# A change to a kernel

A Trainium2 kernel in raw Bass. Each change is traced through the code before it is run; then its result is given, and at the end why.

## The inputs

The reference program's inputs, by name, type and shape:

~~~text
L0_attn_hidden_states: float32 [4, 256, 512]
L0_attn_Wq: float32 [512, 512]
L0_attn_Wk: float32 [128, 512]
L0_attn_Wv: float32 [128, 512]
L0_attn_Wo: float32 [512, 512]
L0_ffn_w_gate: float32 [8, 170, 64]
L0_ffn_w_up: float32 [8, 170, 64]
L0_ffn_w_down: float32 [8, 64, 170]
L1_attn_Wq: float32 [512, 512]
L1_attn_Wk: float32 [512, 512]
L1_attn_Wv: float32 [512, 512]
L1_attn_Wo: float32 [512, 512]
L1_ffn_qweight: int32 [64, 512]
L1_ffn_qzeros: int32 [4, 64]
L1_ffn_scales: float16 [4, 512]
L1_ffn_g_idx: int32 [512]
L1_ffn_bias: float16 [512]
L2_attn_Wq: float32 [512, 512]
L2_attn_Wk: float32 [512, 128]
L2_attn_Wv: float32 [512, 128]
L2_attn_Wo: float32 [512, 512]
L2_ffn_w1: float32 [1792, 512]
L2_ffn_w1_scale: float32 [14, 4]
L2_ffn_w3: float32 [1792, 512]
L2_ffn_w3_scale: float32 [14, 4]
L2_ffn_w2: float32 [512, 1792]
L2_ffn_w2_scale: float32 [4, 14]
L3_attn_Wq: float32 [512, 512]
L3_attn_Wk: float32 [512, 128]
L3_attn_Wv: float32 [512, 128]
L3_attn_Wo: float32 [512, 512]
L3_ffn_U1: float32 [512, 128]
L3_ffn_V1: float32 [128, 2752]
L3_ffn_U2: float32 [1376, 128]
L3_ffn_V2: float32 [128, 512]
L3_ffn_b1: float32 [2752]
L3_ffn_b2: float32 [512]
~~~

## The kernel

This version passes the check below. Parts that the changes do not touch are left out, as marked.

~~~python
from contextlib import ExitStack
import concourse.bass as bass
import numpy as np
from concourse import mybir
F32 = mybir.dt.float32
F32R = mybir.dt.float32r
BF16 = mybir.dt.bfloat16
F16 = mybir.dt.float16
I32 = mybir.dt.int32
ALU = mybir.AluOpType
ACT = mybir.ActivationFunctionType
AX = mybir.AxisListType
# ... lines 13 to 46 left out
def octonion_table():
# ... lines 48 to 57 left out
    which = np.abs(s).argmax(axis=0)
    sign = np.take_along_axis(s, which[None], axis=0)[0]
    return which, sign
# ... lines 61 to 116 left out
        self.sem = ctx.enter_context(nc.semaphore(name))
        self.per_layer = per_layer
    def at(self, layer, n):
        return self.sem, sum(self.per_layer[:layer]) + n
# ... lines 121 to 147 left out
def program(nc, a, out):
    ctx = ExitStack()
    with ctx:
# ... lines 151 to 155 left out
        def place(name, shape, dt, at=None):
# ... lines 157 to 169 left out
        def place_both(name, shape, at=None):
# ... lines 171 to 175 left out
        ident = place("ident", [P, P], F32)
        ident_r = place("ident_r", [P, P], F32R)
# ... lines 178 to 215 left out
        at = [WA]
# ... lines 217 to 289 left out
        at = [R]
        W0_whole, W0 = zip(place_both("Wgate0", [P, KC, HC0 * P], at), place_both("Wup0", [P, KC, HC0 * P], at),
                           place_both("Wdown0", [P, HC0, D], at))
        absum = place("absum", [P, 3], F32, at)
# ... lines 294 to 297 left out
        at = [WP]
# ... lines 299 to 305 left out
        at = [from_xT_lo]
# ... lines 307 to 312 left out
        at = [from_xT_lo + 8192]
# ... lines 314 to 324 left out
        at = [from_zq]
        W1h = [place(f"W1h{i}", [P, D], F16, at) for i in range(2)]
        assert at[0] == from_xT_lo + 16384
        at = [R + after_first]
# ... lines 329 to 331 left out
        at = [names["ctxT0_hi"][0]]
        tanh1 = [place(f"tanh1_{i}", [P, D], F32, at) for i in range(2)]
        at = [R + 102496]
# ... lines 335 to 346 left out
        at = [WB]
# ... lines 348 to 358 left out
        at = [R + 10240]
        PT_lo.append(place("PT_lo1", [P, 512], F32R, at))
        at = [R]
# ... lines 362 to 365 left out
        at = [from_xT_hi]
        ZT_hi, ZT_lo = ([place(f"ZT_{n}{i}", [P, 512], F32R, at) for i in range(2)] for n in ("hi", "lo"))
        silu3 = [place(f"silu3_{i}", [P, D], F32, at) for i in range(2)]
        assert at[0] <= from_xT_lo
        at = [from_xT_lo]
        half3 = [place(f"half3_{i}", [P, 512], F32, at) for i in range(2)]
        splits3 = [("U1", slice(None)), ("U2", slice(None)), ("V2", slice(None)),
                   ("V1", slice(0, 4)), ("V1", slice(4, 8)), ("V1", slice(8, HC3))]
        def part3(W, i):
            name, chunks = splits3[i]
            return W[name][:, :, chunks, :] if name == "V1" else W[name][:]
        B = Banks(nc, ctx)
        x_in = [sem(f"x_loaded{i}") for i in range(SEQS)]
        ident_in = sem("identity_loaded")
        signs_in = sem("signs_loaded")
        const_in = sem("constants_loaded")
        qkv_in = [[sem(f"wqkv_loaded{l}_{i}") for i in range(2)] for l in range(LAYERS)]
        wo_in = sem("wo_loaded")
        ffn_in = [sem(f"ffn_weights_loaded{i}") for i in range(3)]
        ffn1_in = sem("ffn1_weights_loaded")
        bias1_in = sem("bias1_loaded")
        ffn3_in = [sem("ffn3_low_rank_loaded"), sem("ffn3_wide_loaded"), sem("bias2_loaded")]
        scales2_in = sem("block_scales_loaded")
        w2_in = [sem(f"ffn2_chunk_loaded{i}") for i in range(W2BUFS)]
        m_rows = [sem(f"max_rows_placed{i}") for i in range(2)]
        out_done = sem("output_stored")
        def mark(name, per_layer):
            return Mark(nc, ctx, name, per_layer)
        ones_set = mark("ones_set", [3, 0, 0, 0])
        mask_set = mark("mask_set", [3, 0, 0, 0])
        ln_stat = mark("row_stats", [TILES] * 4)
        ln_mom = mark("row_moments", [TILES] * 4)
        ln_var = mark("row_variance", [SEQS] * 4)
        ln_rstd = mark("row_rstd", [SEQS] * 4)
# ... lines 400 to 406 stand in the diff
        padding_set = mark("padding_set", [2, 0, 0, 0])
        tern_ready = mark("ternary_ready", [len(pieces0), 0, 0, 0])
        deq = mark("dequant_steps", [0, 12 + 2 * KC, 0, 0])
        deq_done = mark("dequantised", [0, KC, 0, 0])
        w_scaled = mark("weights_scaled", [0, 0, 2 * HC2, 0])
        w_high = mark("weights_high", [0, 0, 2 * HC2, len(splits3)])
        w_low = mark("weights_low", [0, 0, 2 * HC2, len(splits3)])
        h_high = mark("hidden_high", [2 * HC0, 0, 2 * HC2, 2 * HC3])
        h_low = mark("hidden_low", [2 * HC0, 0, 2 * HC2, 2 * HC3])
        h_used = mark("hidden_used", [2 * (HC0 - 1), 0, 2 * (HC2 - 1), 2 * (HC3 - 1)])
        pz_high = mark("low_rank_high", [0, 0, 0, 4])
        x1_high = mark("x1_high", [0, TILES, 0, 0])
        x1_low = mark("x1_low", [0, TILES, 0, 0])
        gated = mark("output_rows_gated", [0, 0, 0, TILES])
        tanh_done = mark("tanh_done", [0, TILES, CHUNKS2_EARLY, CHUNKS3_EARLY])
        b1_halved = mark("b1_halved", [0, 0, 0, 1])
        gate_formed = mark("gate_formed", [0, 0, 0, CHUNKS3_EARLY])
        bias_set = mark("bias2_parts", [0, 0, 0, 3])
        wqkv_high = mark("wqkv_high", [KC, 0, KC, KC])
        wo_high = mark("wo_high", [KC, 0, KC, KC])
        wqkv_low = mark("wqkv_low", [KC, 0, KC, KC])
        wo_low = mark("wo_low", [KC, 0, KC, KC])
        ctx_scaled = mark("context_scaled", [8 * SEQS] * 4)
        values_turned = mark("weighed_values_turned", [8 * SEQS] * 4)
        ctx_turned = mark("context_turned", [4 * SEQS] * 4)
        ctx_high = mark("context_high", [4 * SEQS, 0, 4 * SEQS, 4 * SEQS])
        ctx_low = mark("context_low", [4 * SEQS, 0, 4 * SEQS, 4 * SEQS])
        rope_part = mark("rope_parts", [48, 0, 48, 48])
        rope_done = mark("rope_done", [16, 0, 16, 16])
        HI = 2
        stack_hi = mark("stack_hi", [16 * HI] * 4)
        stack_lo = mark("stack_lo", [32] * 4)
# ... lines 439 to 462 left out
            return l, gi + 1
        def pair(r, q):
            n = 2 * UNITS
            return 2 * r + q // n, q % n
        block = ctx.enter_context(nc.Block())
        @block.tensor
        def _(pe):
            mm = nc.tensor.matmul
            passed = {}
            def claim(key, bank, n=1):
                ps, earlier = B.claim(key, bank, n)
                for emptied, value in earlier:
                    if passed.get(emptied, 0) < value:
                        pe.wait_ge(emptied, value)
                        passed[emptied] = value
                return ps
            def transposes(l, tiles, banks):
                for t in tiles:
                    key = ("xT", l, t)
                    ps = claim(key, banks[t % len(banks)])
                    pe.wait_ge(*xn_ready.at(l, t + 1))
                    for c in range(KC):
                        ins = nc.tensor.transpose(ps[:, c * P:(c + 1) * P], xn[t][:, c * P:(c + 1) * P], ident[:])
                    ins.then_inc(B.fills(key), 1)
            def gate_up(l, e, bank):
                for which in range(2):
                    half_chunk(l, e, which, bank)
            def half_chunk(l, e, which, bank):
                n, j = divmod(e, HIDDEN_CHUNKS[l])
                tok = slice(n * 512, (n + 1) * 512)
                if which == 0:
                    if l != 3 and j == 0:
# ... lines 495 to 501 stand in the diff
                        pe.wait_ge(*w_low.at(2, e + 1))
                    if l == 3 and j == 0:
# ... lines 504 to 509 stand in the diff
                for c in range(KC):
                    hi, lo = xT_hi[:, c, tok], xT_lo[:, c, tok]
                    if l == 0:
                        w = W0[which][:, c, j * P:(j + 1) * P]
                        terms += [(w, hi), (w, lo)]
                    if l == 2:
                        w = W2_hi[e % W2BUFS][:, KC * which + c, :]
                        terms += [(w, hi), (w, lo), (W2_lo[e % W2BUFS][:, KC * which + c, :], hi)]
                if l == 3:
                    w = W3_hi["V1"][:, which, j, :]
                    terms = [(w, PT_hi[n][:]), (w, PT_lo[n][:]), (W3_lo["V1"][:, which, j, :], PT_hi[n][:])]
                for c, (lh, rh) in enumerate(terms):
                    ins = mm(ps[:], lh, rh, start=(c == 0), stop=(c == len(terms) - 1))
                ins.then_inc(B.fills(key), 1)
            def down(l, e):
                C = HIDDEN_CHUNKS[l]
                n, j = divmod(e, C)
                pe.wait_ge(*h_low.at(l, e + 1))
                if l == 0 and n == 0:
                    pe.wait_ge(*tern_ready.at(0, need_down[j]))
                if l == 3 and e == 0:
                    pe.wait_ge(*w_low.at(3, 2))
                hh, hl = h_hi[l][e % HBUFS[l]], h_lo[l][e % HBUFS[l]]
                for t in range(4) if l != 3 else range(1):
                    tok = slice(t * P, (t + 1) * P)
                    if l == 3:
                        key, bank = ("low2", n), 5 - n
                        w = W3_hi["U2"][:, j, :]
                        terms = [(w, hh[:]), (w, hl[:]), (W3_lo["U2"][:, j, :], hh[:])]
                    else:
                        key, bank = ("out", l, 4 * n + t), 4 + t
                    if l == 0:
                        w = W0[2][:, j, :]
                        terms = [(hh[:, tok], w), (hl[:, tok], w)]
                    if l == 2:
                        w, wl = (y[e % W2BUFS][:, 2 * KC:3 * KC, :].rearrange("p n o -> p (n o)") for y in (W2_hi, W2_lo))
                        terms = [(hh[:, tok], w), (hh[:, tok], wl), (hl[:, tok], w)]
                    if j == 0:
                        claim(key, bank)
                    for c, (lh, rh) in enumerate(terms):
                        ins = mm(B.tensor(key), lh, rh, start=(j == 0 and c == 0), stop=(j == C - 1 and c == len(terms) - 1))
                    if j == C - 1:
                        ins.then_inc(B.fills(key), 1)
                if j != C - 1:
                    ins.then_inc(h_used.sem, 1)
# ... lines 555 to 561 stand in the diff
                ps = claim(key, QKV_BANK)
                for t in range(4 * n, 4 * n + 4):
                    pe.wait_ge(*B.emptied(("xT", 3, t)))
                pe.wait_ge(*w_low.at(3, 1))
                tok = slice(n * 512, (n + 1) * 512)
                for c in range(KC):
                    terms = [(W3_hi["U1"], xT_hi), (W3_hi["U1"], xT_lo), (W3_lo["U1"], xT_hi)]
                    for k, (w, xs) in enumerate(terms):
                        ins = mm(ps[:], w[:, c, :], xs[:, c, tok], start=(c == 0 and k == 0), stop=(c == KC - 1 and k == 2))
                ins.then_inc(B.fills(key), 1)
            def low_rank_out(n):
                pe.wait_ge(*B.emptied(("low2", n)))
                pe.wait_ge(*w_low.at(3, 3))
                pe.wait_ge(*bias_set.at(3, 3))
                for t in range(4 * n, 4 * n + 4):
                    tok = slice((t % 4) * P, (t % 4 + 1) * P)
                    zh, zl = ZT_hi[n][:, tok], ZT_lo[n][:, tok]
                    key = ("out", 3, t)
                    ps = claim(key, 6 + t % 2)
                    mm(ps[:], zh, W3_hi["V2"][:], start=True, stop=False)
                    mm(ps[:], zh, W3_lo["V2"][:], start=False, stop=False)
                    mm(ps[:], zl, W3_hi["V2"][:], start=False, stop=False)
                    mm(ps[:], ones_row[:], b2_hi[:], start=False, stop=False)
                    mm(ps[:], ones_row[:], b2_lo[:], start=False, stop=True).then_inc(B.fills(key), 1)
            def group_values(c):
                if c == 0:
                    pe.wait_ge(*deq.at(1, 12))
                for which, src in ((0, zf), (1, sf)):
                    key = ("group", c, which)
                    ps = claim(key, which)
                    mm(ps[:], onehot[:, c * P:(c + 1) * P], src[:], start=True, stop=True).then_inc(B.fills(key), 1)
            def tile1(t, bank):
                key = ("out", 1, t)
# ... lines 595 to 603 left out
            def project(l, u, tau, bank):
# ... lines 605 to 610 left out
                if u == 0 and tau == 0:
                    pe.wait_ge(*mask_set.at(0, 3))
# ... lines 613 to 631 left out
            def turn_queries(l, u, half, bank):
                for tau in range(2):
# ... lines 634 to 639 left out
                    for p in range(4):
                        ins = nc.tensor.transpose(ps[:, p * P:(p + 1) * P].bitcast(F32R),
                                                  A[l].qstack[tau][:, 8 * half + 2 * p:8 * half + 2 * p + 2, :]
                                                  .rearrange("p h s -> p (h s)"), ident_r[:])
                    ins.then_inc(B.fills(key), 1)
            def turn_keys(l, u, half, bank, banks=1):
# ... lines 646 to 651 left out
                for tau in range(2):
                    for p in range(n):
                        ins = nc.tensor.transpose(ps[:, tau, p * P:(p + 1) * P].bitcast(F32R),
                                                  A[l].kstack[tau][:, n * half + p, :, :].rearrange("p h s -> p (h s)"),
                                                  ident_r[:])
# ... lines 657 to 681 left out
            def turn_max(l, u, bank=None):
# ... lines 683 to 685 left out
                for qb in range(2):
                    ins = nc.tensor.transpose(ps[0:UH, qb * P:(qb + 1) * P], A[l].negmax[u % 2][:, qb, :], ident[:])
# ... lines 688 to 744 left out
            def slot(r, G):
# ... lines 746 to 762 left out
                if r == 0 and (U, g) in PART2_SLOTS:
                    e, which = PART2_SLOTS[U, g]
                    half_chunk(2, e, which, 0)
# ... lines 766 to 792 left out
            def ffn0():
                C = 2 * HC0
                for e in range(C):
# ... lines 796 to 799 left out
                    if e == 1:
                        weight_sum(2)
# ... lines 802 to 897 left out
                low_rank_out(1)
            pe.wait_ge(ident_in, 16)
            transposes(0, range(4), banks=(4, 5, 6, 7))
            weight_sum(0)
            weight_sum(1)
            ffn0()
            for G in range(RUN * GROUPS):
                slot(0, G)
            ffn2()
            for G in range(RUN * GROUPS):
                slot(1, G)
            ffn3()
        @block.scalar
        def _(act):
            copy = ACT.Copy
            def empty(key, dst, src, func=copy, **kw):
                act.wait_ge(*B.filled(key))
                return nc.scalar.activation(dst, src, func, **kw)
            def split3(i):
                act.wait_ge(ffn3_in[0 if i < 3 else 1], 16 * LOADS3[0 if i < 3 else 1])
                nc.scalar.activation(part3(W3_hi, i), part3(W3_whole, i), copy).then_inc(w_high.sem, 1)
                if i == 0:
                    nc.scalar.activation(b1_half[:], b1[:, 0, :], copy, scale=0.5).then_inc(b1_halved.sem, 1)
            def transposes(l, tiles):
                for t in tiles:
                    key = ("xT", l, t)
                    act.wait_ge(*B.filled(key))
                    ps = B.tensor(key).rearrange("p (c t) -> p c t", c=KC)
                    tok = slice(t * P, (t + 1) * P)
                    if l == 1:
                        nc.scalar.activation(xT_whole[:, :, tok], ps, copy).then_inc(B.empties(key), 1)
                    else:
                        nc.scalar.activation(xT_hi[:, :, tok], ps, copy).then_inc(xT_high.sem, 1)
# ... lines 931 to 937 stand in the diff
                nc.scalar.activation(w, w, ACT.Identity, bias=rounder[:, 0:1],
                                     scale=tinv[:, min(i, 2):min(i, 2) + 1]).then_inc(tern_rounded.sem, 1)
            def weights_high(e):
                act.wait_ge(*w_scaled.at(2, e + 1))
                nc.scalar.activation(W2_hi[e % W2BUFS][:], W2_whole[e % W2BUFS][:], copy).then_inc(w_high.sem, 1)
            def gate_silu(l, e):
                n, j = divmod(e, HIDDEN_CHUNKS[l])
                key = ("gate", l, n, j)
                act.wait_ge(*B.filled(key))
                if e >= 2:
                    act.wait_ge(*B.emptied(("up", l) + divmod(e - 2, HIDDEN_CHUNKS[l])))
                kw = {}
                if l == 0:
                    kw = {"scale": tscale[:, 0:1]}
                if l == 3:
                    kw = {"bias": b1[:, 0, j:j + 1]}
                nc.scalar.activation(silu[l][e % 2][:], B.tensor(key), ACT.Silu, **kw).then_inc(B.empties(key), 1)
            def hidden(l, e):
                gate_silu(l, e)
                if l != 3:
                    hidden_high(l, e)
                elif e > 0:
                    hidden_high(l, e - 1)
            def hidden_high(l, e):
                act.wait_ge(*B.emptied(("up", l) + divmod(e, HIDDEN_CHUNKS[l])))
                nc.scalar.activation(h_hi[l][e % HBUFS[l]][:], h_whole[l][e % HBUFS[l]][:], copy).then_inc(h_high.sem, 1)
            def gate_tanh(l, e):
                n, j = divmod(e, HIDDEN_CHUNKS[l])
                key = ("gate", l, n, j)
                act.wait_ge(*B.filled(key))
                if e >= 2:
                    act.wait_ge(*B.emptied(("up", l) + divmod(e - 2, HIDDEN_CHUNKS[l])))
# ... lines 970 to 996 left out
            def split_tile1(t):
# ... lines 998 to 1002 left out
                nc.scalar.activation(x1_hi[t % 2][:], xT_whole[:, :, t * P:(t + 1) * P], copy).then_inc(x1_high.sem, 1)
            def wqkv_high_part(l, p):
# ... lines 1005 to 1007 left out
                nc.scalar.activation(hi, whole, copy).then_inc(wqkv_high.sem, 1)
            def wo_high_part(l, c):
# ... lines 1010 to 1012 left out
                nc.scalar.activation(hi, whole, copy).then_inc(wo_high.sem, 1)
            def low_rank_high(key, dst):
                act.wait_ge(*B.filled(key))
                nc.scalar.activation(dst, B.tensor(key), copy).then_inc(pz_high.sem, 1)
            def ffn0():
                C = 2 * HC0
                for e in range(C):
                    if e + 2 < HC0 + LAG[0]:
                        for m, j in pieces0[after_step[e + 1]:after_step[e + 2]]:
# ... lines 1022 to 1106 left out
            def bias2_high():
                act.wait_ge(ffn3_in[2], 16)
                nc.scalar.activation(b2_hi[:], b2_whole[:], copy).then_inc(bias_set.sem, 1)
            def take_projection(l, u, tau):
# ... lines 1111 to 1120 left out
                ins = nc.scalar.activation(A[l].qk[i % 2][:, 0:nqk, :], ps[:, 0:nqk * HD].rearrange("p (h d) -> p h d", d=HD), copy)
                if GQA[l]:
                    nc.scalar.activation(A[l].V[u % 4][:, tau, 0:4, 0:HD], ps[:, 320:384].rearrange("p (h d) -> p h d", d=HD),
                                         copy).then_inc(B.empties(key), 1)
                else:
# ... lines 1126 to 1128 left out
                    nc.scalar.activation(A[l].V[u % 4][:, tau, :, 0:HD],
                                         B.tensor(key)[:, 0:256].rearrange("p (h d) -> p h d", d=HD),
                                         copy).then_inc(B.empties(key), 1)
            def stack_high(l, u, tau):
# ... lines 1133 to 1146 left out
                nc.scalar.activation(dst, src[:, 0:UH, :].unsqueeze(2).to_broadcast([P, UH, 2, HD]), copy).then_inc(stack_hi.sem, 1)
                nc.scalar.activation(ks[:, :, 0:32].rearrange("p n (s d) -> p n s d", d=SPLIT),
                                     src[:, UH:UH + n, :].unsqueeze(2).to_broadcast([P, n, 2, HD]), copy).then_inc(stack_hi.sem, 1)
            def take_stacks(l, u, half):
                for tau in range(2):
                    key = ("qT", l, u, tau, half)
                    act.wait_ge(*B.filled(key))
                    nc.scalar.activation(A[l].qT[u % 2][:, 4 * half:4 * half + 4, tau * P:(tau + 1) * P],
                                         B.tensor(key).rearrange("p (a t) -> p a t", a=4), copy).then_inc(B.empties(key), 1)
            def take_key_stacks(l, u, half):
                if GQA[l]:
                    key = ("kT", l, u, half)
                    act.wait_ge(*B.filled(key))
                    nc.scalar.activation(A[l].kT[u % 2][:, A[l].key_step * half, :], B.tensor(key)[:, 0:SEQ],
                                         copy).then_inc(B.empties(key), 1)
# ... lines 1162 to 1173 left out
            def take_pv(r, G):
# ... lines 1175 to 1179 left out
                nc.scalar.activation(A[l].pv[gi % 2][:], B.tensor(key)[:, 0:SEQ], copy).then_inc(B.empties(key), 1)
            def context_high(r, q):
                l, qi = pair(r, q)
                if GQA[l]:
                    act.wait_ge(*ctx_turned.at(l, qi + 1))
                    nc.scalar.activation(ctx_hi[r][:, q % RING, :], ctx_whole[r][:, q % RING, :], copy).then_inc(ctx_high.sem, 1)
            def slot(r, G):
# ... lines 1187 to 1198 left out
                    stack_high(*unit(r, U + 2), g)
                if g % 2 == 1 and U + 3 < RUN:
                    take_projection(*unit(r, U + 3), g // 2)
                if r == 0 and (U, g) in SPLIT1_SLOTS:
                    split_tile1(SPLIT1_SLOTS[U, g])
                if r == 0 and (U, g) in WEIGHTS2_SLOTS:
                    weights_high(WEIGHTS2_SLOTS[U, g])
                if r == 0 and (U, g) in HIDDEN2_SLOTS:
                    gate_tanh(2, HIDDEN2_SLOTS[U, g])
                    hidden_high(2, HIDDEN2_SLOTS[U, g])
                if U == 1:
                    wo_high_part(2 * r, g)
                if r == 1 and (U, g) in LOW3_SLOTS:
                    n = LOW3_SLOTS[U, g]
                    low_rank_high(("low", n), PT_hi[n][:])
                if r == 1 and (U, g) in CHUNK3_SLOTS:
                    gate_tanh(3, CHUNK3_SLOTS[U, g])
                    if CHUNK3_SLOTS[U, g] > 0:
                        hidden_high(3, CHUNK3_SLOTS[U, g] - 1)
                if tile_turned(U, g) is not None:
                    transposes(2 * r + 1, (tile_turned(U, g),))
                if r == 0 and (U, g) in TILE1_SLOTS:
                    out_tile(1, TILE1_SLOTS[U, g])
                if r == 0 and (U, g) in TURN2_SLOTS:
                    transposes(2, (TURN2_SLOTS[U, g],))
                if G >= 1:
                    take_pv(r, G - 1)
                if r == 1 and U == 2:
                    wqkv_high_part(3, g)
                if r == 1:
                    for c in WO3_SLOTS.get((U, g), ()):
                        wo_high_part(3, c)
# ... lines 1231 to 1241 stand in the diff
                slot(0, G)
            ffn2()
            for G in range(RUN * GROUPS):
                slot(1, G)
            ffn3()
        @block.vector
        def _(dve):
            v = nc.vector
            def row_statistics(l, b, tiles=(0, 1)):
                for t in [2 * b + tau for tau in tiles]:
                    if l == 0:
                        dve.wait_ge(x_in[b], 16)
                    else:
                        dve.wait_ge(*x_done.at(l - 1, t + 1))
                    v.bn_stats(stats[:, t, :], x[:, t, :]).then_inc(ln_stat.sem, 1)
                if tiles[-1] == 0:
                    return
                for t in (2 * b, 2 * b + 1):
                    dve.wait_ge(*ln_stat.at(l, t + 1))
                    v.bn_aggr(moments[:, t, :], stats[:, t, :]).then_inc(ln_mom.sem, 1)
                dve.wait_ge(*ln_mom.at(l, 2 * b + 2))
                v.tensor_scalar(vareps[:, 2 * b:2 * b + 2], moments[:, 2 * b:2 * b + 2, 1], EPS, None,
                                ALU.add).then_inc(ln_var.sem, 1)
            def transposed_low(l, t):
                key = ("xT", l, t)
                tok = slice(t * P, (t + 1) * P)
                if l == 2 and t == 0:
                    dve.wait_ge(*B.filled(("out", 1, TILES - 1)))
                dve.wait_ge(*xT_high.at(l, t + 1))
                v.tensor_tensor(xT_lo[:, :, tok], B.tensor(key).rearrange("p (c t) -> p c t", c=KC),
                                xT_hi[:, :, tok].bitcast(F32), ALU.subtract).then_inc(B.empties(key), 1)
            def scale_rows(l, b):
                dve.wait_ge(*ln_rstd.at(l, b + 1))
                for t in (2 * b, 2 * b + 1):
                    dst, src = xn[t][:], x[:, t, :]
                    if l == 1:
                        dst = xn[t][:].rearrange("p (s r) -> p r s", s=8)
                        src = x[:, t, :].rearrange("p (r s) -> p r s", s=8)
                    v.tensor_scalar(dst, src, moments[:, t, 0:1], rstd[:, t:t + 1], ALU.subtract,
                                    ALU.mult).then_inc(xn_ready.sem, 1)
            def weight_mean(m):
                key = ("wsum", m)
                dve.wait_ge(*B.filled(key))
                copies = 1 if m == 2 else 2
                ins = v.tensor_scalar(tscale[:, m:m + 1], B.tensor(key)[:, 0:1], 1.0 / (copies * HID0 * D // OCT), None, ALU.mult)
                ins.then_inc(B.empties(key), 1)
                dve.wait_ge(*B.emptied(key))
                v.reciprocal(tinv[:, m:m + 1], tscale[:, m:m + 1]).then_inc(inverse_mean.sem, 1)
            def weight_sum(m):
                dve.wait_ge(ffn_in[m], 16)
                W = compact0[m][:] if m < 2 else W0_whole[2][:, :, 0:D // OCT]
                v.tensor_reduce(absum[:, m:m + 1], W, AX.XY, ALU.add,
                                apply_absolute_value=True).then_inc(abs_summed.sem, 1)
            def clip_source(i):
# ... lines 1296 to 1301 stand in the diff
                        clip_source(2 + k)
                for m, k in pieces0[i0:i1]:
                    dve.wait_ge(*tern_clipped.at(0, m + 1 if m < 2 else 3 + k))
                    if m == 2:
                        w = ternary_source(2 + k)
                        v.scalar_tensor_tensor(W0[2][:, k, :].rearrange("p (k o) -> p k o", k=OCT), w, ROUND,
                                               sign_hid[:, k, :].unsqueeze(2).to_broadcast(list(w.shape)),
                                               ALU.subtract, ALU.mult).then_inc(tern_ready.sem, 1)
                        continue
                    for c in range(KC):
                        j = 2 * (c ^ k)
                        dst = W0[m][:, c, 2 * k * WIDTH0:(2 * k + 2) * WIDTH0].rearrange("p (k o) -> p k o", k=2)
                        ins = v.scalar_tensor_tensor(dst, compact0[m][:, j:j + 2, :], ROUND,
                                                     sign_in[:, c, 2 * k:2 * k + 2].unsqueeze(2).to_broadcast([P, 2, WIDTH0]),
                                                     ALU.subtract, ALU.mult)
                    ins.then_inc(tern_ready.sem, 1)
            def unpack(part):
                def words(c):
                    for half in range(2):
                        r = slice(64 * half, 64 * half + 64)
                        v.tensor_scalar(W1n[r, c, :], W1q[r, :], 4 * (2 * c + half), 15,
                                        ALU.logical_shift_right, ALU.bitwise_and).then_inc(deq.sem, 1)
                if part == 0:
                    dve.wait_ge(ffn1_in, 16 * LOADS1)
                    for s in range(8):
                        v.tensor_scalar(zn[:, :, s], zq[:], 4 * s, 15, ALU.logical_shift_right,
                                        ALU.bitwise_and).then_inc(deq.sem, 1)
                if 1 <= part <= 2:
                    words(2 * part - 2)
                    words(2 * part - 1)
                if part == 3:
                    dve.wait_ge(*deq.at(1, 8 + 2 * KC))
                    v.tensor_scalar(zf[:], zn[:].rearrange("g c s -> g (c s)"), 1.0, None, ALU.add).then_inc(deq.sem, 1)
# ... lines 1335 to 1391 left out
                    v.scalar_tensor_tensor(t, t, 1.0, half3[e % 2][:], ALU.add, ALU.mult).then_inc(gate_formed.sem, 1)
                    dve.wait_ge(*gate_formed.at(3, e + 1))
                dve.wait_ge(*B.filled(key))
                if e >= HBUFS[l]:
                    dve.wait_ge(*chunk_used(l, e - HBUFS[l]))
                if l == 2:
                    v.scalar_tensor_tensor(h, B.tensor(key), 0.5, t, ALU.mult, ALU.mult).then_inc(B.empties(key), 1)
                    dve.wait_ge(*h_high.at(l, e + 1))
                    v.tensor_tensor(h_lo[l][e % HBUFS[l]][:], h, h_hi[l][e % HBUFS[l]][:].bitcast(F32),
                                    ALU.subtract).then_inc(h_low.sem, 1)
                else:
                    v.scalar_tensor_tensor(h, B.tensor(key), b1[:, 1, j:j + 1], t, ALU.add,
                                           ALU.mult).then_inc(B.empties(key), 1)
            def gate_tile1(t):
                key = ("out", 1, t)
                dve.wait_ge(*tanh_done.at(1, t + 1))
                v.scalar_tensor_tensor(gate[:, t, :], tanh1[t % 2][:], 1.0, B.tensor(key), ALU.add,
                                       ALU.mult).then_inc(B.empties(key), 1)
            def low_rank_low(i, key, high, dst):
                dve.wait_ge(*pz_high.at(3, i + 1))
                v.tensor_tensor(dst, B.tensor(key), high.bitcast(F32), ALU.subtract).then_inc(B.empties(key), 1)
            def store_rows(l, t):
                key = ("O", l, t // 2, t % 2)
                dve.wait_ge(*B.filled(key))
                v.tensor_copy(gate[:, t, :], B.tensor(key)).then_inc(B.empties(key), 1)
            def gate_rows(l, t):
                dve.wait_ge(*B.emptied(("O", l, t // 2, t % 2)))
                dve.wait_ge(*B.emptied(("out", l, t)))
                v.tensor_tensor(gate[:, t, :], gate[:, t, :], silu3[t % 2][:], ALU.mult).then_inc(gated.sem, 1)
                dve.wait_ge(*gated.at(l, t + 1))
                v.tensor_tensor(x[:, t, :], x[:, t, :], gate[:, t, :], ALU.add).then_inc(x_done.sem, 1)
            def wqkv_low_part(l, p):
                hi, whole, lo = wqkv_piece(l, p)
# ... lines 1425 to 1434 stand in the diff
                        weight_mean(2)
                    if e + 2 in LATE_ROWS:
                        row_statistics(0, LATE_ROWS[e + 2][0] // 2)
                    if e + 1 in LATE_ROWS:
# ... lines 1439 to 1445 stand in the diff
                        ternary(after_step[e + 1], after_step[e + 2])
                    hidden(0, e)
                    for t in LATE_ROWS.get(e, ()):
                        transposed_low(0, t)
                    if HC0 < e <= HC0 + 4:
                        wqkv_low_part(0, e - HC0 - 1)
                    if e == 2 * HC0 - 4:
                        rope(0, 0, 0)
                    if e == 2 * HC0 - 3:
                        rope(0, 0, 1)
                    if e == 2 * HC0 - 2:
                        rope(0, 1, 0)
                rope(0, 1, 1)
                for half in range(2):
                    take_key_stacks(0, 0, half)
                for G in range(GROUPS):
                    for qb in range(2):
                        row_max(0, G, qb)
                take_max(0, 0)
                rope(0, 2, 0)
                take_key_stacks(0, 1, 0)
                for qb in range(2):
                    row_max(0, GROUPS, qb)
            def ffn2():
                last = RUN * GROUPS - 1
                C = 2 * HC2
                turn_values(0, last - 1)
                turn_context(0, last // 2 - 1)
                turn_values(0, last)
                scale_weights(CHUNKS2_EARLY + 1)
                hidden(2, CHUNKS2_EARLY)
                turn_context(0, last // 2)
                scale_weights(CHUNKS2_EARLY + 2)
# ... lines 1479 to 1634 left out
                    transposed_low(3, tile_turned(U, g))
                for ll, b, tau in rows_projected(r, U, g):
                    t = 2 * b + tau
                    if ll == 3:
                        store_rows(ll, t)
                    else:
                        residual(ll, b, tau)
                if g == 2 and U + 1 < RUN:
                    take_max(*unit(r, U + 1))
                if g == 0 and U + 2 < RUN and ROPE[unit(r, U + 2)[0]]:
                    rope(*unit(r, U + 2), 1)
                if g == 3 and U + 3 < RUN and ROPE[unit(r, U + 3)[0]]:
                    rope(*unit(r, U + 3), 0)
                if g == 1 and U % 2 == 1 and 3 <= U <= 9:
                    row_statistics(2 * r + 1, (U - 3) // 2, (0,))
                if g == 3 and U % 2 == 1 and 3 <= U <= 9:
                    row_statistics(2 * r + 1, (U - 3) // 2, (1,))
                if g == 0 and U % 2 == 0 and 4 <= U <= 10:
                    scale_rows(2 * r + 1, (U - 4) // 2)
                if r == 0 and (U, g) in UNPACK_SLOTS:
                    unpack(UNPACK_SLOTS[U, g])
                if r == 0 and (U, g) in STATS2_SLOTS:
                    row_statistics(2, STATS2_SLOTS[U, g])
                if r == 0 and (U, g) in SCALE2_SLOTS:
                    scale_rows(2, SCALE2_SLOTS[U, g])
                if r == 0 and (U, g) in TILE1_SLOTS:
                    gate_tile1(TILE1_SLOTS[U, g])
                if r == 0 and (U, g) in TURN2_SLOTS:
                    transposed_low(2, TURN2_SLOTS[U, g])
            v.memset(ones[:], 1.0).then_inc(ones_set.sem, 1)
            v.memset(minus_half[:], -0.5).then_inc(ones_set.sem, 1)
            v.memset(rounder[:], ROUND).then_inc(ones_set.sem, 1)
            row_statistics(0, 0)
# ... lines 1668 to 1679 stand in the diff
            ffn2()
            for G in range(RUN * GROUPS):
                slot(1, G)
            ffn3()
        @block.gpsimd
        def _(pool):
            gp = nc.gpsimd
            def inverse_deviation(l, b):
                pool.wait_ge(*ln_var.at(l, b + 1))
                gp.tensor_tensor(rstd[:, 2 * b:2 * b + 2], vareps[:, 2 * b:2 * b + 2], minus_half[:, 0:2],
                                 ALU.pow).then_inc(ln_rstd.sem, 1)
            def weights_low(l, i):
                pool.wait_ge(*w_high.at(l, i + 1))
                if l == 2:
                    for k in range(0, 3 * KC, KC):
                        hi, whole, lo = (W[i % W2BUFS][:, k:k + KC, :] for W in (W2_hi, W2_whole, W2_lo))
                        ins = gp.tensor_tensor(lo, whole, hi.bitcast(F32), ALU.subtract)
                else:
                    hi, whole, lo = (part3(W, i) for W in (W3_hi, W3_whole, W3_lo))
                    ins = gp.tensor_tensor(lo, whole, hi.bitcast(F32), ALU.subtract)
                ins.then_inc(w_low.sem, 1)
            def hidden_low(e):
                pool.wait_ge(*h_high.at(3, e + 1))
                gp.tensor_tensor(h_lo[3][e % HBUFS[3]][:], h_whole[3][e % HBUFS[3]][:], h_hi[3][e % HBUFS[3]][:].bitcast(F32),
                                 ALU.subtract).then_inc(h_low.sem, 1)
            def wo_low_part(l, c):
                hi, whole, lo = wo_piece(l, c)
                pool.wait_ge(*wo_high.at(l, c + 1))
                gp.tensor_tensor(lo, whole, hi.bitcast(F32), ALU.subtract).then_inc(wo_low.sem, 1)
            def wqkv_low_part(l, p):
                hi, whole, lo = wqkv_piece(l, p)
                pool.wait_ge(*wqkv_high.at(l, p + 1))
                gp.tensor_tensor(lo, whole, hi.bitcast(F32), ALU.subtract).then_inc(wqkv_low.sem, 1)
# ... lines 1713 to 1844 left out
        def _(sp):
# ... lines 1846 to 1848 left out
            load(ident[:], a["ident"], ident_in)
# ... lines 1850 to 1949 left out
def layouts(inputs):
# ... lines 1951 to 1953 left out
    o["ident"] = eye
# ... lines 1955 to 1964 left out
    which, sign = octonion_table()
# ... lines 1966 to 1993 left out
    assert (which == np.arange(OCT)[:, None] ^ np.arange(OCT)[None, :]).all()
# ... lines 1995 to 1997 left out
    w = g["L0_ffn_w_down"][which].transpose(0, 3, 1, 2).reshape(HID0, D)
# ... lines 1999 to 2044 left out
~~~

## The check

Each version is built for the chip and then run in the instruction-level simulator with its race detector on. The run must end, and the outputs must be finite and agree with the reference within bounds. A version can fail by a data race, a semaphore race, a deadlock, NaN or inf, wrong values, a read of memory that it has not written, or a refusal by the build. The simulator fills memory that was never written with NaN and refuses most reads of bytes that still belong to an earlier tile.

## Change 1, to the kernel above

~~~diff
--- before.py
+++ after.py
@@ -400,7 +400,8 @@
         xn_ready = mark("rows_normalised", [TILES] * 4)
         xT_high = mark("xT_high", [TILES, 0, TILES, TILES])
         pieces0, need_gate_up, need_down, after_step = ternary_pieces()
-        abs_summed = mark("weights_abs_summed", [3, 0, 0, 0])
+        gate_summed = mark("gate_weights_abs_summed", [1, 0, 0, 0])
+        abs_summed = mark("weights_abs_summed", [2, 0, 0, 0])
         inverse_mean = mark("inverse_mean", [3, 0, 0, 0])
         tern_rounded = mark("ternary_rounded", [2 + HC0, 0, 0, 0])
         tern_clipped = mark("ternary_clipped", [2 + HC0, 0, 0, 0])
@@ -495,7 +496,7 @@
                         for t in range(4 * n, 4 * n + 4):
                             pe.wait_ge(*B.emptied(("xT", l, t)))
                     if l == 0 and n == 0:
-                        pe.wait_ge(*tern_ready.at(0, need_gate_up[j]))
+                        pe.wait_ge(*tern_ready.at(0, need_gate_up[j] - (j == 0)))
                         if j == HC0 - 1:
                             pe.wait_ge(*padding_set.at(0, 2))
                     if l == 2:
@@ -504,6 +505,8 @@
                         pe.wait_ge(*B.emptied(("low", n)))
                     if l == 3 and n == 0 and j % 4 == 0:
                         pe.wait_ge(*w_low.at(3, 4 + j // 4))
+                if which == 1 and l == 0 and e == 0:
+                    pe.wait_ge(*tern_ready.at(0, need_gate_up[0]))
                 key = (("gate", "up")[which], l, n, j)
                 ps = claim(key, bank + which)
                 terms = []
@@ -555,7 +558,7 @@
             def weight_sum(m):
                 key = ("wsum", m)
                 ps = claim(key, (0, 1, 4)[m])
-                pe.wait_ge(*abs_summed.at(0, m + 1))
+                pe.wait_ge(*(abs_summed.at(0, m) if m else gate_summed.at(0, 1)))
                 mm(ps[:, 0:1], ones[:], absum[:, m:m + 1], start=True, stop=True).then_inc(B.fills(key), 1)
             def low_rank_in(n):
                 key = ("low", n)
@@ -931,7 +934,7 @@
             def weight_sum(m):
                 act.wait_ge(ffn_in[m], 16)
                 nc.scalar.activation(W0_whole[m][:, 0, 0:HID0].rearrange("p (k o) -> p k o", k=OCT), compact0[m][:], ACT.Abs,
-                                     accum_out=absum[:, m:m + 1]).then_inc(abs_summed.sem, 1)
+                                     accum_out=absum[:, m:m + 1]).then_inc(gate_summed.sem, 1)
             def round_source(i):
                 act.wait_ge(*inverse_mean.at(0, min(i, 2) + 1))
                 w = ternary_source(i)
@@ -1231,11 +1234,12 @@
                 if r == 1 and (U, g) in SPLIT3_SLOTS:
                     split3(SPLIT3_SLOTS[U, g])
             act.wait_ge(*ones_set.at(0, 3))
+            act.wait_ge(ident_in, 16)
+            nc.scalar.activation(ident_r[:], ident[:], copy).then_inc(mask_set.sem, 1)
             weight_sum(0)
-            transposes(0, range(2))
-            weight_sum(1)
-            transposes(0, (2, 3))
+            transposes(0, range(3))
             round_source(0)
+            transposes(0, (3,))
             round_source(1)
             ffn0()
             for G in range(RUN * GROUPS):
@@ -1296,6 +1300,13 @@
                 dve.wait_ge(*tern_rounded.at(0, i + 1))
                 w = ternary_source(i)
                 v.tensor_scalar(w, w, ROUND - 1.0, ROUND + 1.0, ALU.max, ALU.min).then_inc(tern_clipped.sem, 1)
+            def first_pieces():
+                clip_source(0)
+                ternary(0, 1)
+                transposed_low(0, 2)
+                transposed_low(0, 3)
+                clip_source(1)
+                ternary(1, 2)
             def ternary(i0, i1):
                 for m, k in pieces0[i0:i1]:
                     if m == 2:
@@ -1425,10 +1436,9 @@
                 dve.wait_ge(*wqkv_high.at(l, p + 1))
                 v.tensor_tensor(lo, whole, hi.bitcast(F32), ALU.subtract).then_inc(wqkv_low.sem, 1)
             def ffn0():
-                clip_source(0)
-                clip_source(1)
                 dve.wait_ge(signs_in, 32)
-                ternary(0, after_step[1])
+                first_pieces()
+                ternary(2, after_step[1])
                 for e in range(2 * HC0):
                     if e == 1:
                         weight_sum(2)
@@ -1439,7 +1449,6 @@
                         scale_rows(0, LATE_ROWS[e + 1][0] // 2)
                     if e == 2:
                         dve.wait_ge(const_in, 16 * CONSTS)
-                        v.tensor_copy(ident_r[:], ident[:]).then_inc(mask_set.sem, 1)
                         v.tensor_copy(cut_rows[:], cut_rows_f[:]).then_inc(mask_set.sem, 1)
                         v.tensor_copy(cut_keys[:], cut_keys_f[:]).then_inc(mask_set.sem, 1)
                     if e + 2 < HC0 + LAG[0]:
@@ -1668,12 +1677,11 @@
             row_statistics(0, 1)
             scale_rows(0, 0)
             scale_rows(0, 1)
+            weight_sum(1)
+            weight_mean(0)
+            weight_mean(1)
             transposed_low(0, 0)
             transposed_low(0, 1)
-            weight_mean(0)
-            weight_mean(1)
-            transposed_low(0, 2)
-            transposed_low(0, 3)
             ffn0()
             for G in range(RUN * GROUPS):
                 slot(0, G)
~~~

### Trace

1. Hunks in order.
- `gate_summed` [1,0,0,0] is new and `abs_summed` shrinks from 3 to 2.
- PE gate chunk 0 waits for one ternary piece fewer.
- PE up chunk 0 gains its own wait on `tern_ready`.
- PE `weight_sum(m)` picks `gate_summed` or `abs_summed.at(0, m)`.
- ACT `weight_sum` increments `gate_summed`.
- The ACT prologue copies `ident_r`, drops `weight_sum(1)`, and puts `round_source(0)` before tile 3.
- DVE gets `first_pieces`, and `ffn0` calls it.
- DVE drops its `ident_r` copy.
- The DVE prologue adds `weight_sum(1)` and moves the means ahead of tiles 0 and 1.

2. Sum semaphores. ACT now calls only `weight_sum(0)` in the printed prologue, so `gate_summed` goes 0 to 1. DVE calls `weight_sum(1)` in the prologue and `weight_sum(2)` at e == 1, so `abs_summed` goes to 1, then 2. PE waits `gate_summed` 1 for m=0, `abs_summed` 1 for m=1 and 2 for m=2. Each wait has one producing engine and one possible increment. Other waits on `abs_summed` in left-out lines cannot be seen.

3. Is DVE `weight_sum(1)` legal, and who writes its input? It waits `ffn_in[1]` at 16, then reads `compact0[1][:]`, which is three-dimensional: it is indexed `[:, j:j + 2, :]` and matches the (k o) view in ACT. `AX.XY` reduces the two free dimensions to `absum[:, 1:2]`, fp32 in SBUF. The branch `compact0[m][:] if m < 2` already exists. ACT writes only `absum[:, 0:1]`, other bytes.

4. In-place hazard on `compact0[1]`. `round_source(1)` overwrites it after `inverse_mean.at(0, 2)`. That value needs `weight_mean(1)`, which needs the PE fill of ("wsum", 1), which needs `abs_summed` 1, posted by the reduce on completion. The read is over before the write. For `compact0[0]` the chain is ACT's sum, `gate_summed`, PE, `weight_mean(0)`, `inverse_mean` 1, `round_source(0)`.

5. Does the scratch output of ACT's sum collide with the pieces? ACT writes `W0_whole[0][:, 0, 0:HID0]`. DVE writes `W0[0]` in `ternary(0, 1)` after `tern_clipped` 1, behind `tern_rounded` 1 and the chain of step 4. That is ordered. For m=1 the scratch write has vanished, and the pieces write all of `W0[1]` columns 0 to HID0 for every c, so nothing depended on it.

6. Are `ones` visible to PE at `weight_sum(1)`, whose producer is now DVE? PE has already passed `weight_sum(0)`. ACT posted `gate_summed` only after `ones_set.at(0, 3)`. All three memsets therefore precede both matmuls.

7. `ident_r`. ACT waits `ident_in` 16, the full DMA increment that PE also waits for, then copies fp32 `ident` into F32R `ident_r`. An ACT write of F32R is what `xT_hi` also receives. `ident_r` is placed without a shared cursor, next to `ident`. Its printed readers are the transposes in `turn_queries` and `turn_keys`; `project` at u=0, tau=0 waits `mask_set.at(0, 3)`.

8. Can `mask_set` be met by different increments now that two engines post it? ACT posts one and DVE two, total 3. A wait for 3 needs every one. ACT's increment is also ahead of its `weight_sum(0)` on the same queue, whose result leads through PE to `weight_mean(0)` and only later to DVE's two copies at e == 2. The Trainium skill calls the ScalarE queue strict FIFO. No smaller `mask_set` value is waited for in the printed lines.

9. Prologue run for deadlock.
- DVE: scales tiles 0 to 3 (`xn_ready` 4), then reduces, then waits wsum 0.
- PE: transposes 0 to 3 into banks 4 to 7, then wsum 0 into bank 0 and wsum 1 into bank 1.
- ACT: `ident_r`, sum 0, `xT_high` 1, 2, 3, then waits `inverse_mean` 1.
- DVE: means 0 and 1 give `inverse_mean` 2; tiles 0 and 1 need `xT_high` 1 and 2, both coming.
- ACT: `tern_rounded` 1, `xT_high` 4, `tern_rounded` 2.
- DVE: signs at 32, clip 0 on rounded 1, a piece, tile 2 on `xT_high` 3, tile 3 on 4, clip 1 on rounded 2, a piece.
ACT never waits for tiles 2 and 3 to be emptied in this stretch, so no cycle appears.

10. Does the reordering of DVE empties upset PSUM accounting? Claim order is T0 to T3, w0, w1. The earlier DVE order was T0, T1, w0, w1, T2, T3, which did not follow claim order either. Tiles sit in banks 4 to 7 and sums in 0 and 1; within each bank the order is unchanged. `transposed_low` still waits `xT_high`, so ACT and DVE do not read one bank together.

11. Piece waits. `first_pieces` does piece 0 after clip 0 only. `ternary` waits `tern_clipped.at(0, m + 1)`, so piece 0 must have m=0, or DVE waits for a clip that it issues later. `ternary_pieces` is left out. The gate wait `need_gate_up[0] - 1` and the later up wait fit pieces (0, 0), (1, 0) and a need of 2. Piece k=0 covers `W0[m]` columns 0 to 2·WIDTH0 for all c, and the gate reads columns 0:128 of `W0[0]` only. The natural order of gate before up, needed together by chunk 0, supports it; no printed line contradicts it.

12. Up chunk: at l=0, e=0, which=1 PE waits the full need before claiming its bank, so `W0[1]` piece 0 is finished. For j ≥ 1 nothing is subtracted. For n=1 the waits were passed in order. The gate chunk still waits all four `emptied(("xT", 0, t))`, so `xT_lo` of tiles 2 and 3 is there despite their later place on DVE.

13. The rest: `ternary(2, after_step[1])` continues the same list after both clips. `signs_in` still precedes the first piece. `tscale[:, 0:1]` in `gate_silu` follows `inverse_mean` waits on ACT. `weight_mean(2)` comes after the e == 1 sum as before. The one added semaphore is small against the 256 on the core, of which some are reserved; the exact total is partly left out.

14. Weighing: no ordering is lost in the printed lines. The riskiest new access is the gate matmul of chunk 0 reading `W0[0]` one piece early. It is closed by `tern_ready.at(0, need_gate_up[j] - (j == 0))`, provided piece 0 is the gate's, with the up wait covering the second. Remaining doubt lies in the unprinted piece order and unseen waits on `abs_summed`. The forecast is a pass.

Verdict before the run: it passes the check (chance of passing: 85 in 100).

### Result

The version passed the check. It also gave the right result on a Trainium2 chip.

## Why change 1 passed

A near version failed with a semaphore race:

~~~text
SemaphoreRace: DVE (I-13065) increments semaphore 156:weights_abs_summed from 1 to 2 and is not ordered after PE (I-333)'s wait for it >= 1, which can be met by Activation (I-10206) (incremented it to 1) and also by this update: on hardware the wait may pass after either.
~~~

From that version to this one:

~~~diff
--- before.py
+++ after.py
@@ -401,5 +401,6 @@
         xT_high = mark("xT_high", [TILES, 0, TILES, TILES])
         pieces0, need_gate_up, need_down, after_step = ternary_pieces()
-        abs_summed = mark("weights_abs_summed", [3, 0, 0, 0])
+        gate_summed = mark("gate_weights_abs_summed", [1, 0, 0, 0])
+        abs_summed = mark("weights_abs_summed", [2, 0, 0, 0])
         inverse_mean = mark("inverse_mean", [3, 0, 0, 0])
         tern_rounded = mark("ternary_rounded", [2 + HC0, 0, 0, 0])
@@ -558,5 +559,5 @@
                 key = ("wsum", m)
                 ps = claim(key, (0, 1, 4)[m])
-                pe.wait_ge(*abs_summed.at(0, m + 1))
+                pe.wait_ge(*(abs_summed.at(0, m) if m else gate_summed.at(0, 1)))
                 mm(ps[:, 0:1], ones[:], absum[:, m:m + 1], start=True, stop=True).then_inc(B.fills(key), 1)
             def low_rank_in(n):
@@ -934,5 +935,5 @@
                 act.wait_ge(ffn_in[m], 16)
                 nc.scalar.activation(W0_whole[m][:, 0, 0:HID0].rearrange("p (k o) -> p k o", k=OCT), compact0[m][:], ACT.Abs,
-                                     accum_out=absum[:, m:m + 1]).then_inc(abs_summed.sem, 1)
+                                     accum_out=absum[:, m:m + 1]).then_inc(gate_summed.sem, 1)
             def round_source(i):
                 act.wait_ge(*inverse_mean.at(0, min(i, 2) + 1))
~~~

The change moves the m=1 sum from ACT to DVE, so the first two sums, which PE waits for one after the other, now come from two engines. The easiest break was one semaphore fed by both. In the near version ACT's sum and DVE's sums all incremented `weights_abs_summed`, while PE waited `abs_summed.at(0, m + 1)`. The message says that PE's wait for >= 1 can be met by the Activation's increment and also by the DVE update from 1 to 2. Nothing orders ACT's sum 0 against DVE's `weight_sum(1)`, so DVE's could arrive first and PE would multiply `absum[:, 0:1]` before ACT had written it.

The passing version gives ACT's sum its own semaphore: `.then_inc(gate_summed.sem, 1)`. PE waits `gate_summed.at(0, 1)` for m=0 and `abs_summed.at(0, m)` for the others. `abs_summed` then has one producer, DVE, which issues sum 1 in its prologue and sum 2 at e == 1, so 1 and 2 each name one increment. The rule behind the message is that an increment which a wait did not count, and by which the wait could also be met in place of one that it counted, must be ordered after that wait or after the increments that it counted. In the kernel before, ACT made sums 0 and 1, and DVE made sum 2 only after ternary pieces that depend on both means, so the shared counter was ordered.

The trace in hindsight. Step 2 decided it: "Each wait has one producing engine and one possible increment". Step 4 supplied the chain that keeps the in-place rounding behind the reduce. Step 11 rested on the left-out `ternary_pieces`, inferring a gate piece first and a need of 2; step 2 left unseen waits on `abs_summed` open, and step 8 spoke only for printed `mask_set` waits. The pass settles these for the checker, and the right result on the chip agrees with it. The trace did not say what one shared counter would have done, which the near version's run shows.

To carry over. When one of several producers of a counted semaphore moves to another engine, check for each awaited value whether an increment from either engine could meet it, and whether a chain of waits orders the one that is not counted after the counted one or after the wait.
